# A change to a kernel

A Trainium2 kernel in Tile for eight cores. Each change is traced through the code before it is run; then its result is given, and at the end why.

## The inputs

From the reference program:

~~~python
kernel_name = 'mk_prb_d1_jaxref_r4_87a0d9'
~~~

The reference program's inputs, by name, type and shape, before any split over the cores:

~~~text
L0_attn_x: bfloat16 [2, 2048, 256]
L0_attn_Wq: bfloat16 [256, 256]
L0_attn_bq: bfloat16 [256]
L0_attn_Wk: bfloat16 [256, 256]
L0_attn_bk: bfloat16 [256]
L0_attn_Wv: bfloat16 [256, 256]
L0_attn_bv: bfloat16 [256]
L0_attn_Wo: bfloat16 [256, 256]
L0_attn_bo: bfloat16 [256]
L0_attn_relative_k: bfloat16 [511, 16]
L0_attn_relative_v: bfloat16 [511, 16]
L0_ffn_router_w: bfloat16 [8, 256]
L0_ffn_gate_w: bfloat16 [8, 256, 512]
L0_ffn_gate_b: bfloat16 [8, 512]
L0_ffn_up_w: bfloat16 [8, 256, 512]
L0_ffn_up_b: bfloat16 [8, 512]
L0_ffn_down_w: bfloat16 [8, 512, 256]
L0_ffn_down_b: bfloat16 [8, 256]
~~~

## The kernel

This version passes the check below. Parts that the changes do not touch are left out, as marked.

~~~python
import numpy as np
import concourse.bass as bass
from concourse import mybir
BF = mybir.dt.bfloat16
F32 = mybir.dt.float32
I32 = mybir.dt.int32
ALU = mybir.AluOpType
ACT = mybir.ActivationFunctionType
AX = mybir.AxisListType
ENG = mybir.EngineType
NB = 16
NCH = 8
UMIN = -796
TW = 1308
WMIN = -831
A1W = 768
NW1 = 448
NW2 = 708
EXT = 1535
E_PRO = 4
SUM_LO, SUM_HI = 1e-25, 1e25
def input_shard_spec():
    return {"L0_attn_x": ("core_a", None, None)}
def band_kind(c, rb):
    lo, hi = 256 * c, 256 * c + 255
    if rb * 128 - hi > 255:
        return 1
    if rb * 128 + 127 - lo < -766:
        return -1
    return 0
def consts():
    parts = []
    parts.append(np.eye(128))
    bc = np.zeros((128, 128))
# ... lines 35 to 48 stand in the diff
    for q in range(128):
        k, h2 = q % 32, (q // 32) % 2
        for kind in range(3):
# ... lines 52 to 57 stand in the diff
    parts.append(m8)
    parts.append(np.ones((128, 1)))
    return np.concatenate(parts, axis=1).astype(np.float32)
def kernel(tc, ins, outs):
    nc = tc.nc
    out = outs[0]
    x = ins["L0_attn_x"]
    q64 = (nc.sync.partition_id() % 4) * 64
    relk = ins["L0_attn_relative_k"]
    relv = ins["L0_attn_relative_v"]
    CT = nc.inline_tensor(consts(), name="consts_tab")
    per_cm = tc.sbuf_pool(name="per", bufs=1)
    per = per_cm.__enter__()
    work_cm = tc.sbuf_pool(name="work", bufs=2)
    work = work_cm.__enter__()
    dram_cm = tc.tile_pool(name="dram", bufs=1, space=bass.MemoryType.DRAM)
    dram = dram_cm.__enter__()
    w_cm = tc.sbuf_pool(name="wts", bufs=2)
    wpool = w_cm.__enter__()
    pro_cm = tc.sbuf_pool(name="pro", bufs=1)
    pro = pro_cm.__enter__()
    pp_cm = tc.psum_pool(name="pp", bufs=8)
    pp = pp_cm.__enter__()
    xo = per.tile([128, 4, 256], BF, name="xo")
# ... lines 82 to 88 stand in the diff
        wsb[nme] = pro.tile([128, 2, 256], BF, name="w_" + nme)
    xb = pro.tile([128, NB, 256], BF, name="xb")
    def load_w(nme):
        nc.sync.dma_start(out=wsb[nme][:], in_=ins["L0_attn_" + nme].rearrange("(o p) d -> p o d", p=128))
    load_w("Wq")
    nc.sync.dma_start(out=xb[:, 0:4], in_=x[0, 0:512].rearrange("(b p) d -> p b d", p=128))
    load_w("Wk")
    for i in range(1, 4):
        nc.sync.dma_start(out=xb[:, 4 * i:4 * i + 4], in_=x[0, 512 * i:512 * i + 512].rearrange("(b p) d -> p b d", p=128))
    load_w("Wv")
    rel8 = pro.tile([8, 2, 16], BF, name="rel8")
    rel2 = pro.tile([2, 16], BF, name="rel2")
    for a, t in ((0, 0), (1, 510)):
        nc.scalar.dma_start(out=rel8[:, a], in_=relk[t:t + 1].to_broadcast([8, 16]))
        nc.scalar.dma_start(out=rel2[a:a + 1], in_=relk[t:t + 1])
    bqp = pro.tile([8, 2, 16], BF, name="bqp")
# ... lines 105 to 110 stand in the diff
    nc.sync.dma_start(out=gub[:, 0], in_=ins["L0_ffn_gate_b"].rearrange("e (f p) -> (e f) p", p=128))
    nc.sync.dma_start(out=gub[:, 1], in_=ins["L0_ffn_up_b"].rearrange("e (f p) -> (e f) p", p=128))
    rk_sb = pro.tile([128, 4, 16], BF, name="rk_sb")
    nc.sync.dma_start(out=rk_sb[:, 0:3], in_=relk[0:384].rearrange("(t p) k -> p t k", p=128))
    nc.sync.dma_start(out=rk_sb[0:127, 3], in_=relk[384:511])
    bv3 = pro.tile([128, 256], BF, name="bv3")
    nc.sync.dma_start(out=bv3[:], in_=ins["L0_attn_bv"][:].unsqueeze(0).to_broadcast([128, 256]))
    rv2 = pro.tile([128, 2, 16], BF, name="rv2")
    for a, t in ((0, 0), (1, 510)):
        nc.sync.dma_start(out=rv2[:, a], in_=relv[t:t + 1].to_broadcast([128, 16]))
    experts = {}
    def load_expert(e):
        gw = wpool.tile([128, 2, 512], BF, name="gw")
        uw = wpool.tile([128, 2, 512], BF, name="uw")
        dw = wpool.tile([128, 4, 256], BF, name="dw")
        nc.sync.dma_start(out=gw[:], in_=ins["L0_ffn_gate_w"][e].rearrange("(k p) f -> p k f", p=128))
        nc.sync.dma_start(out=uw[:], in_=ins["L0_ffn_up_w"][e].rearrange("(k p) f -> p k f", p=128))
        nc.sync.dma_start(out=dw[:], in_=ins["L0_ffn_down_w"][e].rearrange("(k p) f -> p k f", p=128))
        experts[e] = (gw, uw, dw)
    load_expert(0)
    ext_v = dram.tile([EXT, 16], BF, name="ext_v")
    nc.sync.dma_start(out=ext_v[0:257], in_=relv[0:1].to_broadcast([257, 16]))
    nc.sync.dma_start(out=ext_v[257:768], in_=relv[:, :])
    nc.sync.dma_start(out=ext_v[768:1279], in_=relv[:, :])
    nc.sync.dma_start(out=ext_v[1279:1535], in_=relv[510:511].to_broadcast([256, 16]))
    load_expert(1)
    load_w("Wo")
    dbo = pro.tile([9, 256], BF, name="dbo")
    nc.sync.dma_start(out=dbo[0:8], in_=ins["L0_ffn_down_b"][:, :])
# ... lines 140 to 156 stand in the diff
        mv = pro.tile([128, n, 2], F32, name="mv%d" % n, bufs=3)
        for j in range(n):
            st = pro.tile([128, 6], F32, name="bnst", bufs=4)
            nc.vector.bn_stats(st[:], src[:, j])
            nc.vector.bn_aggr(mv[:, j], st[:])
        ve = pro.tile([128, n], F32, name="ve%d" % n, bufs=3)
        nc.vector.tensor_scalar_add(ve[:], mv[:, :, 1], 1e-5)
        rs = pro.tile([128, n], F32, name="rs%d" % n, bufs=3)
        nc.gpsimd.tensor_tensor(rs[:], ve[:], eps[:].to_broadcast([128, n]), op=ALU.pow)
        nm = pro.tile([128, n], F32, name="nm%d" % n, bufs=3)
        nc.vector.scalar_tensor_tensor(nm[:], mv[:, :, 0], -1.0, rs[:], ALU.mult, ALU.mult)
        return mv, rs, nm
    def psum(shape, dt=F32):
        return pp.tile(shape, dt, name="pp")
    mvo, rso, nmo = ln_stats(xo, 4)
    xn_o = pro.tile([128, 4, 256], BF, name="xn_o")
    for t in range(4):
        nc.vector.tensor_scalar(xn_o[:, t], xo[:, t], mvo[:, t, 0:1], rso[:, t:t + 1], ALU.subtract, ALU.mult)
    xnT = per.tile([128, 2, 512], BF, name="xnT")
    pt = psum([128, 2, 512], BF)
    for kt in range(2):
        for t in range(4):
            nc.tensor.transpose(pt[:, kt, 128 * t:128 * t + 128], xn_o[:, t, 128 * kt:128 * kt + 128], ident)
    nc.scalar.copy(xnT[:], pt[:])
    def wT(nme):
        pt = psum([128, 2, 256], BF)
        for o in range(2):
            for kt in range(2):
                nc.tensor.transpose(pt[:, kt, 128 * o:128 * o + 128], wsb[nme][:, o, 128 * kt:128 * kt + 128], ident)
        return pt
    rp = pro.tile([2, 8, 16], BF, name="rp")
    nc.vector.tensor_copy(rp[:], rel2[:].unsqueeze(1).to_broadcast([2, 8, 16]))
    bqd = pro.tile([8, 2, 2, 32], F32, name="bqd")
    nc.vector.memset(bqd[:], 0.0)
    bqr = pro.tile([8, 2, 2, 16], F32, name="bqr")
    nc.vector.tensor_tensor(bqr[:], bqp[:].unsqueeze(2).to_broadcast([8, 2, 2, 16]), rel8[:].unsqueeze(1).to_broadcast([8, 2, 2, 16]), op=ALU.mult)
    bqs = pro.tile([8, 2, 2], F32, name="bqs")
    nc.vector.reduce_sum(bqs[:], bqr[:], axis=AX.X)
    for a in range(2):
        nc.vector.tensor_copy(bqd[:, a, :, 0:16], bqp[:])
        nc.vector.tensor_copy(bqd[:, a, :, 16:20:2], bqs[:])
# ... lines 198 to 214 stand in the diff
    nc.vector.tensor_copy(rcol[:], ptb[:])
# ... lines 216 to 222 stand in the diff
    wvT = pro.tile([128, 2, 256], BF, name="wvT")
    nc.gpsimd.memset(wkP[:], 0.0)
    nc.gpsimd.memset(wqP[:], 0.0)
    pt = wT("Wq")
    v = pt[:].rearrange("p a (h k) -> p (a h) k", h=16)
    nc.vector.tensor_copy(wqP[:].rearrange("p a h k -> p (a h) k")[:, :, 0:16], v)
    nc.scalar.copy(wqR[:].rearrange("p a h r k -> p (a h) r k"), v.unsqueeze(2).to_broadcast([128, 32, 2, 16]))
    pr = psum([128, 2, 16, 2])
    for kt in range(2):
        for o in range(2):
            nc.tensor.matmul(pr[:, kt, 8 * o:8 * o + 8], wsb["Wq"][:, o, 128 * kt:128 * kt + 128], Rsel[:], start=True, stop=True)
    nc.vector.tensor_copy(wqP[:].rearrange("p a h k -> p (a h) k")[:, :, 16:20:2], pr[:].rearrange("p a h v -> p (a h) v"))
    pt = wT("Wk")
    nc.vector.tensor_copy(wkP[:].rearrange("p a h k -> p (a h) k")[:, :, 0:16], pt[:].rearrange("p a (h k) -> p (a h) k", h=16))
# ... lines 237 to 244 stand in the diff
            for hf in range(2):
                rhs = xnT[:, kt].rearrange("p (c f l) -> p c f l", c=8, f=2)[:, :, hf, :]
# ... lines 247 to 254 stand in the diff
        nc.tensor.transpose(pt[:, 128 * t:128 * t + n], rk_sb[0:n, t], ident[0:n, 0:n])
    extT = pro.tile([16, EXT + 1], BF, name="extT")
    nc.vector.tensor_copy(extT[:, 257:768], pt[:, 0:511])
    nc.vector.tensor_copy(extT[:, 768:1279], pt[:, 0:511])
    nc.vector.tensor_copy(extT[:, 0:257], pt[:, 0:1].to_broadcast([16, 257]))
    nc.vector.tensor_copy(extT[:, 1279:1536], pt[:, 510:511].to_broadcast([16, 257]))
    ext_k = dram.tile([16, EXT + 1], BF, name="ext_k")
    nc.sync.dma_start(out=ext_k[:], in_=extT[:])
    T = per.tile([128, TW], BF, name="T")
    for hf in range(2):
        for i in range(4):
            r0 = 64 * hf + 16 * i
            nc.sync.dma_start(out=T[r0:r0 + 16, :], in_=ext_k[:, bass.ds(227 - 32 * hf - i - q64, TW)])
    Kb = per.tile([128, 4, 2048], BF, name="Kb")
    Km = per.tile([128, 4, 2048], BF, name="Km")
    Vb = per.tile([128, NB, 288], BF, name="Vb")
    Vl = per.tile([128, 8, 288], BF, name="Vl")
    Vh = per.tile([128, 12, 288], BF, name="Vh")
    for vt in (Vb, Vh, Vl):
        nc.gpsimd.memset(vt[:, :, 16:272:17], 1.0)
        nc.gpsimd.memset(vt[:, :, 272:288], 1.0)
    bvl = bv3[:].rearrange("p (h k) -> p h k", h=16)
    rvb = [rv2[:, a].unsqueeze(1).to_broadcast([128, 16, 16]) for a in range(2)]
    def vview(vt, k):
        return vt[:, k, 0:272].rearrange("p (h k) -> p h k", h=16)[:, :, 0:16]
    for g4 in range(4):
        mv, rs, nm = ln_stats(xb[:, 4 * g4:4 * g4 + 4], 4)
        xn = pro.tile([128, 4, 256], BF, name="xn", bufs=2)
        for j in range(4):
            if j < 3:
                nc.scalar.activation(xn[:, j], xb[:, 4 * g4 + j], ACT.Identity, bias=nm[:, j:j + 1], scale=rs[:, j:j + 1])
            else:
                nc.gpsimd.tensor_scalar(xn[:, j], xb[:, 4 * g4 + j], mv[:, j, 0:1], rs[:, j:j + 1], ALU.subtract, ALU.mult)
        xbT = pro.tile([128, 2, 512], BF, name="xbT", bufs=2)
        pt = psum([128, 2, 512], BF)
        for kt in range(2):
            for j in range(4):
                nc.tensor.transpose(pt[:, kt, 128 * j:128 * j + 128], xn[:, j, 128 * kt:128 * kt + 128], ident)
        nc.vector.tensor_copy(xbT[:], pt[:])
        cs = slice(512 * g4, 512 * g4 + 512)
        for tt in range(4):
            pk = psum([128, 512])
            for kt in range(2):
                nc.tensor.matmul(pk[:], wkP[:, kt, 4 * tt:4 * tt + 4, :].rearrange("p h k -> p (h k)"), xbT[:, kt], start=kt == 0, stop=kt == 1)
            nc.scalar.activation(Kb[:, tt, cs], pk[:], ACT.Identity, bias=kbias[:, tt:tt + 1], scale=0.25)
        nc.sync.dma_start(out=Km[64:128, :, cs], in_=Kb[0:64, :, cs])
        nc.sync.dma_start(out=Km[0:64, :, cs], in_=Kb[64:128, :, cs])
        for j in range(4):
            rb = 4 * g4 + j
            pv = psum([128, 256])
            for kt in range(2):
                nc.tensor.matmul(pv[:], xbT[:, kt, 128 * j:128 * j + 128], wvT[:, kt], start=kt == 0, stop=kt == 1)
            nc.vector.tensor_tensor(vview(Vb, rb), pv[:].rearrange("p (h k) -> p h k", h=16), bvl, op=ALU.add)
            if rb >= 4:
                nc.gpsimd.tensor_tensor(vview(Vh, rb - 4), vview(Vb, rb), rvb[1], op=ALU.add)
    Qb = per.tile([128, 8, 8, 16, 4], BF, name="Qb")
    for h in range(16):
        pq = psum([128, 8, 8, 2])
        for kt in range(2):
            for hf in range(2):
                for j in range(2):
                    rhs = xnT[:, kt].rearrange("p (c f g j i) -> p c f g j i", c=8, f=2, g=8, j=2)[:, :, hf, :, j, :]
                    r0 = 64 * hf + 32 * j
                    nc.tensor.matmul(pq[r0:r0 + 32], wqR[:, kt, h].rearrange("p r k -> p (r k)"), rhs, start=kt == 0, stop=kt == 1)
        for j in range(2):
            nc.vector.scalar_tensor_tensor(
                Qb[:, :, :, h, 2 * j:2 * j + 2].rearrange("p c g i -> p (c g) i"), pq[:].rearrange("p c g i -> p (c g) i"), bias[:, 16 + h:17 + h],
                mq[:, 2 * j:2 * j + 2].unsqueeze(1).to_broadcast([128, 64, 2]), ALU.add, ALU.mult)
    pt = psum([128, 64], BF)
    for a in range(2):
        nc.tensor.transpose(pt[:, 32 * a:32 * a + 32], gub[:, a], ident[0:32, 0:32])
    gu = per.tile([128, 64], F32, name="gu")
    nc.vector.tensor_copy(gu[:], pt[:])
    gbh = per.tile([128, 32], F32, name="gbh")
    nc.vector.tensor_scalar_mul(gbh[:], gu[:, 0:32], 0.5)
    xnf = pro.tile([128, 4, 256], F32, name="xnf")
    for t in range(4):
        nc.gpsimd.tensor_scalar(xnf[:, t], xo[:, t], mvo[:, t, 0:1], rso[:, t:t + 1], ALU.subtract, ALU.mult)
    xnTf = pro.tile([128, 2, 512], F32, name="xnTf")
    for kt in range(2):
        pt = psum([128, 512])
        for t in range(4):
            nc.tensor.transpose(pt[:, 128 * t:128 * t + 128], xnf[:, t, 128 * kt:128 * kt + 128], identf)
        nc.scalar.copy(xnTf[:, kt], pt[:])
# ... lines 339 to 341 left out
    pt = psum([128, 2, 8])
    for kt in range(2):
        nc.tensor.transpose(pt[:, kt], rwf[:, 128 * kt:128 * kt + 128], identf[0:8, 0:8])
    nc.vector.tensor_copy(rwT[:], pt[:])
    pw = per.tile([128, 4, 8], F32, name="pw")
    lg = pro.tile([128, 4, 8], F32, name="lg")
    pt = psum([128, 4, 8])
    for t in range(4):
        for kt in range(2):
            nc.tensor.matmul(pt[:, t], xnTf[:, kt, 128 * t:128 * t + 128], rwT[:, kt], start=kt == 0, stop=kt == 1)
# ... lines 352 to 356 left out
    nc.vector.tensor_tensor(ex[:], lg[:], top[:, :, 0:1].to_broadcast([128, 4, 8]), op=ALU.subtract)
    nc.scalar.activation(ex[:], ex[:], ACT.Exp)
    mk = pro.tile([128, 4, 8], F32, name="mk")
    nc.vector.tensor_tensor(mk[:], lg[:], top[:, :, 1:2].to_broadcast([128, 4, 8]), op=ALU.is_ge)
    z = pro.tile([128, 4, 2], F32, name="z")
    nc.vector.reduce_sum(z[:, :, 0:1], ex[:], axis=AX.X)
    nc.vector.tensor_tensor(ex[:], ex[:], mk[:], op=ALU.mult)
    nc.vector.reduce_sum(z[:, :, 1:2], ex[:], axis=AX.X)
    den = pro.tile([128, 4, 1], F32, name="den")
    nc.vector.scalar_tensor_tensor(den[:], z[:, :, 0:1], 1e-9, z[:, :, 1:2], ALU.mult, ALU.add)
    nc.vector.reciprocal(den[:], den[:])
    pf = pro.tile([128, 4, 9], F32, name="pf")
    nc.vector.memset(pf[:], 1.0)
    nc.vector.tensor_tensor(pf[:, :, 0:8], ex[:], den[:].to_broadcast([128, 4, 8]), op=ALU.mult)
    nc.vector.tensor_scalar_mul(pw[:], pf[:, :, 0:8], 0.5)
    dbf = pro.tile([9, 256], F32, name="dbf")
    nc.vector.tensor_copy(dbf[:], dbo[:])
    y = per.tile([128, 4, 256], F32, name="y")
    pfT = pro.tile([9, 4, 128], F32, name="pfT")
    pt = psum([9, 4, 128])
    for t in range(4):
        nc.tensor.transpose(pt[:, t], pf[:, t], identf)
    nc.vector.tensor_copy(pfT[:], pt[:])
    for t in range(4):
        pt = psum([128, 256])
        nc.tensor.matmul(pt[:], pfT[:, t], dbf[:], start=True, stop=True)
        nc.vector.tensor_tensor(y[:, t], pt[:], xo[:, t], op=ALU.add)
    woc = pro.tile([128, 2, 16, 32], BF, name="woc")
    nc.gpsimd.memset(woc[:], 0.0)
    nc.gpsimd.tensor_copy(woc[:].rearrange("p o h k -> p (o h) k")[:, :, 0:16], wsb["Wo"][:].rearrange("p o (h k) -> p (o h) k", h=16))
    woP = per.tile([128, 4, 256], BF, name="woP")
    pt = psum([128, 4, 256], BF)
    for hb in range(4):
        for o in range(2):
# ... lines 391 to 429 stand in the diff
    evf = ext_v[:].rearrange("a k -> (a k)")
    def load_A(dst, w0, n):
        base = evf[bass.ds((192 + w0 - q64) * 16, n * 16)]
        src = bass.AP(base.tensor, base.offset, [[16, 128], [1, n * 16]], runtime_checks=base.runtime_checks, dep_tracking_offset=base.dep_tracking_offset)
        nc.sync.dma_start(out=dst, in_=src)
    A1 = per.tile([128, NW1 * 16], BF, name="A1")
    load_A(A1[:], A1W, NW1)
    pp_cm.__exit__(None, None, None)
    pro_cm.__exit__(None, None, None)
    late_cm = tc.sbuf_pool(name="late", bufs=1, reuse_waits="tile")
# ... lines 440 to 459 stand in the diff
            for hf in range(2):
                K = Kb if p % 2 == hf else Km
# ... lines 462 to 468 stand in the diff
                u = 128 * rb - 256 * c - 4 * g - UMIN
                for hf in range(2):
                    nc.tensor.matmul(
                        s[:, hf, :, 4 * g:4 * g + 4], T[64 * hf:64 * hf + 64, u:u + 128],
# ... lines 473 to 545 stand in the diff
        pc = misc([1, 1])
        nc.tensor.matmul(pc[:], ok[:, 1:2], onesf, start=True, stop=True)
        cnt = work.tile([1, 1], I32, name="cnt")
# ... lines 549 to 601 stand in the diff
            nc.vector.tensor_tensor(yo[:, t], y[:, t], yat[:, t], op=ALU.add)
        every = late.tile([128, 8, n * 256], BF, name="every%d" % n)
        with tc.collective(replica_groups=[list(range(8))], shared_outs=[every[:]], sems=1) as cc:
            (recv,) = cc.sems
            cc.remote_dma_broadcast_einops(every[:], yo[:, ts[0]:ts[0] + n].rearrange("p t d -> p (t d)"), remote_sem=recv, repeat="R p f -> S p R f")
            cc.wait_inc(recv, 16, acquire=[every[:]])
        ov = out[:, :, :].rearrange("b (t c q r) d -> b t c r q d", t=4, c=2, q=4)
        k = 0
        for i, t in enumerate(ts):
            for ch in range(2):
                for b in range(2):
# ... lines 613 to 648 stand in the diff
        cm.__exit__(None, None, None)
~~~

## The check

Each version is built for the chip and then run in the instruction-level simulator with its race detector on. The run must end, and the outputs must be finite and agree with the reference within bounds. A version can fail by a data race, a semaphore race, a deadlock, NaN or inf, wrong values, a read of memory that it has not written, or a refusal by the build. The simulator fills memory that was never written with NaN and refuses most reads of bytes that still belong to an earlier tile. Tile gives a tile its slot at its first write; tiles of one tag take their slots in the order in which the code first writes them, while other ready work may be reordered; a deadlock over slots is found when the kernel is built.

## Change 1, to the kernel above

~~~diff
--- before.py
+++ after.py
@@ -35,14 +35,14 @@
     for m in range(128):
         bc[32 * (m // 32) + 16, m] = 1.0
     parts.append(bc)
-    s = np.zeros((128, 4, 32))
+    s = np.zeros((128, 2, 32))
     for q in range(128):
-        s[q, q // 32, q % 16] = 1.0
-    parts.append(s.reshape(128, 128))
-    mr = np.zeros((128, 2))
+        s[q, q // 64, q % 16] = 1.0
+    parts.append(s.reshape(128, 64))
+    mr = np.zeros((128, 4))
     mq = np.zeros((128, 4))
     for q in range(128):
-        mr[q, 1 - (q % 32) // 16] = 1.0
+        mr[q, 3 - (q % 64) // 16] = 1.0
         mq[q, (q % 64) // 16] = 1.0
     parts += [mr, mq]
     mk = np.zeros((128, 3, 2))
@@ -52,6 +52,12 @@
             if k < 16 or (kind == 0 and k == 16) or (kind == 2 and k == 18):
                 mk[q, kind, h2] = 1.0
     parts.append(mk.reshape(128, 6))
+    m32 = np.zeros((128, 2))
+    for q in range(128):
+        for a in range(2):
+            if q % 32 < 16 or q % 32 == 16 + 2 * a:
+                m32[q, a] = 1.0
+    parts.append(m32)
     m8 = np.zeros((128, 8))
     for q in range(128):
         m8[q, q // 16] = 1.0
@@ -82,7 +88,7 @@
     for ch in range(2):
         src = x[0].rearrange("(t c r) d -> c r t d", t=4, c=2, r=256)[ch]
         nc.sync.dma_start(out=xo[64 * ch:64 * ch + 64], in_=src[bass.ds(q64, 64)])
-    cf = per.tile([128, 405], F32, name="cf")
+    cf = per.tile([128, 345], F32, name="cf")
     nc.scalar.dma_start(out=cf[:], in_=CT[:, :])
     wsb = {}
     for nme in ("Wq", "Wk", "Wv", "Wo"):
@@ -105,6 +111,8 @@
     nc.scalar.dma_start(out=bqp[:], in_=ins["L0_attn_bq"].rearrange("(t h k) -> t h k", t=8, h=2))
     bkk = pro.tile([4, 4, 16], BF, name="bkk")
     nc.scalar.dma_start(out=bkk[:], in_=ins["L0_attn_bk"].rearrange("(t h k) -> t h k", t=4, h=4))
+    bq44 = pro.tile([4, 4, 16], BF, name="bq44")
+    nc.scalar.dma_start(out=bq44[:], in_=ins["L0_attn_bq"].rearrange("(t h k) -> t h k", t=4, h=4))
     bq16 = pro.tile([16, 16], BF, name="bq16")
     nc.scalar.dma_start(out=bq16[:], in_=ins["L0_attn_bq"].rearrange("(h k) -> h k", h=16))
     gub = pro.tile([32, 2, 128], BF, name="gub")
@@ -140,17 +148,18 @@
     nc.sync.dma_start(out=dbo[8:9], in_=ins["L0_attn_bo"][:].unsqueeze(0))
     rw = pro.tile([8, 256], BF, name="rw")
     nc.sync.dma_start(out=rw[:], in_=ins["L0_ffn_router_w"][:, :])
-    cb = per.tile([128, 405], BF, name="cb")
+    cb = per.tile([128, 345], BF, name="cb")
     nc.vector.tensor_copy(cb[:], cf[:])
     identf = cf[:, 0:128]
     ident = cb[:, 0:128]
     bcb = cb[:, 128:256]
-    ssel = cb[:, 256:384].rearrange("p (j m) -> p j m", j=4)
-    mr = cb[:, 384:386]
-    mq = cb[:, 386:390]
-    mkf = cf[:, 390:396].rearrange("p (k h) -> p k h", k=3)
-    m8 = cf[:, 396:404]
-    onesf = cf[:, 404:405]
+    ssel = cb[:, 256:320].rearrange("p (j m) -> p j m", j=2)
+    mr = cb[:, 320:324]
+    mq = cb[:, 324:328]
+    mkf = cf[:, 328:334].rearrange("p (k h) -> p k h", k=3)
+    m32 = cf[:, 334:336]
+    m8 = cf[:, 336:344]
+    onesf = cf[:, 344:345]
     eps = per.tile([128, 1], F32, name="eps")
     nc.vector.memset(eps[:], -0.5)
     def ln_stats(src, n):
@@ -198,17 +207,25 @@
     bkd = pro.tile([4, 4, 32], F32, name="bkd")
     nc.vector.memset(bkd[:], 4.0)
     nc.vector.tensor_copy(bkd[:, :, 0:16], bkk[:])
+    bqf = pro.tile([4, 4, 32], F32, name="bqf")
+    nc.vector.memset(bqf[:], 0.0)
+    nc.vector.tensor_copy(bqf[:, :, 0:16], bq44[:])
+    bqr4 = pro.tile([4, 4, 2, 16], F32, name="bqr4")
+    nc.vector.tensor_tensor(bqr4[:], bq44[:].unsqueeze(2).to_broadcast([4, 4, 2, 16]), rel8[0:4].unsqueeze(1).to_broadcast([4, 4, 2, 16]), op=ALU.mult)
+    bqs4 = pro.tile([4, 4, 2], F32, name="bqs4")
+    nc.vector.reduce_sum(bqs4[:], bqr4[:], axis=AX.X)
+    nc.vector.tensor_copy(bqf[:, :, 16:20:2], bqs4[:])
     bq4 = pro.tile([16, 8, 16], F32, name="bq4")
     nc.vector.tensor_copy(bq4[:], bq16[:].unsqueeze(1).to_broadcast([16, 8, 16]))
     ptf = psum([128, 32])
     nc.tensor.transpose(ptf[:, 0:8], bqd[:].rearrange("t a h k -> t (a h k)"), identf[0:8, 0:8])
     nc.tensor.transpose(ptf[:, 8:12], bkd[:].rearrange("t h k -> t (h k)"), identf[0:4, 0:4])
+    nc.tensor.transpose(ptf[:, 12:16], bqf[:].rearrange("t h k -> t (h k)"), identf[0:4, 0:4])
     nc.tensor.transpose(ptf[:, 16:32], bq4[:].rearrange("h r k -> h (r k)"), identf[0:16, 0:16])
     ptb = psum([128, 2], BF)
     nc.tensor.transpose(ptb[:], rp[:].rearrange("t h k -> t (h k)"), ident[0:2, 0:2])
     bias = per.tile([128, 32], F32, name="bias")
-    nc.vector.tensor_copy(bias[:, 0:12], ptf[:, 0:12])
-    nc.vector.tensor_copy(bias[:, 16:32], ptf[:, 16:32])
+    nc.vector.tensor_copy(bias[:], ptf[:])
     kbias = per.tile([128, 4], F32, name="kbias")
     nc.vector.tensor_scalar_mul(kbias[:], bias[:, 8:12], 0.25)
     rcol = pro.tile([128, 2], F32, name="rcol")
@@ -216,7 +233,7 @@
     Rsel = pro.tile([128, 8, 2], BF, name="Rsel")
     nc.vector.tensor_tensor(Rsel[:], m8.unsqueeze(2).to_broadcast([128, 8, 2]), rcol[:].unsqueeze(1).to_broadcast([128, 8, 2]), op=ALU.mult)
     bm = pro.tile([128, 6, 8], F32, name="bm")
-    nc.vector.tensor_tensor(bm[:], bias[:, 0:8].unsqueeze(1).to_broadcast([128, 6, 8]), cf[:, 390:396].unsqueeze(2).to_broadcast([128, 6, 8]), op=ALU.mult)
+    nc.vector.tensor_tensor(bm[:], bias[:, 0:8].unsqueeze(1).to_broadcast([128, 6, 8]), cf[:, 328:334].unsqueeze(2).to_broadcast([128, 6, 8]), op=ALU.mult)
     wqP = pro.tile([128, 2, 16, 32], BF, name="wqP")
     wkP = pro.tile([128, 2, 16, 32], BF, name="wkP")
     wqR = pro.tile([128, 2, 16, 2, 16], BF, name="wqR")
@@ -237,8 +254,8 @@
     pt = wT("Wv")
     nc.scalar.copy(wvT[:], pt[:])
     Qk = per.tile([128, 8, 8, 2, 32], BF, name="Qk")
-    Ql = per.tile([128, 8, 4, 2, 32], BF, name="Ql")
-    Qh = per.tile([128, 8, 6, 2, 32], BF, name="Qh")
+    Qm = per.tile([128, 8, 8, 2, 32], BF, name="Qm")
+    Qf = per.tile([128, 2, 4, 512], BF, name="Qf")
     for p in range(8):
         pq = psum([128, 8, 32])
         for kt in range(2):
@@ -247,8 +264,14 @@
                 nc.tensor.matmul(pq[64 * hf:64 * hf + 64], wqP[:, kt, 2 * p:2 * p + 2].rearrange("p h k -> p (h k)"), rhs, start=kt == 0, stop=kt == 1)
         for h2 in range(2):
             nc.vector.tensor_scalar(Qk[:, p, :, h2, :], pq[:], bias[:, p:p + 1], mkf[:, 1, h2:h2 + 1], ALU.add, ALU.mult)
-            nc.scalar.activation(Qh[:, p, :, h2, :], pq[:, 0:6], ACT.Identity, bias=bm[:, 4 + h2, p:p + 1], scale=mkf[:, 2, h2:h2 + 1])
-            nc.scalar.activation(Ql[:, p, :, h2, :], pq[:, 4:8], ACT.Identity, bias=bm[:, h2, p:p + 1], scale=mkf[:, 0, h2:h2 + 1])
+            nc.scalar.activation(Qm[:, p, 0:8:2, h2, :], pq[:, 0:8:2], ACT.Identity, bias=bm[:, 4 + h2, p:p + 1], scale=mkf[:, 2, h2:h2 + 1])
+            nc.scalar.activation(Qm[:, p, 1:8:2, h2, :], pq[:, 1:8:2], ACT.Identity, bias=bm[:, h2, p:p + 1], scale=mkf[:, 0, h2:h2 + 1])
+    for hb in range(4):
+        pq = psum([128, 512])
+        for kt in range(2):
+            nc.tensor.matmul(pq[:], wqP[:, kt, 4 * hb:4 * hb + 4].rearrange("p h k -> p (h k)"), xnT[:, kt], start=kt == 0, stop=kt == 1)
+        for a in range(2):
+            nc.vector.tensor_scalar(Qf[:, a, hb], pq[:], bias[:, 12 + hb:13 + hb], m32[:, a:a + 1], ALU.add, ALU.mult)
     pt = psum([16, 512], BF)
     for t in range(4):
         n = 128 if t < 3 else 127
@@ -391,39 +414,39 @@
             nc.tensor.transpose(pt[:, hb, 128 * o:128 * o + 128], woc[:, o, 4 * hb:4 * hb + 4, :].rearrange("p h k -> p (h k)"), ident)
     nc.vector.tensor_copy(woP[:], pt[:])
     hts = {}
-    def ffn_up(e, f, pm):
+    def ffn_up(e, f, pm, t0, n):
         gw, uw, _ = experts[e]
-        if f == 0:
+        if f == 0 and t0 == 0:
             hts[e] = work.tile([128, 4, 512], BF, name="hT", bufs=1)
         hT = hts[e]
-        pg = pm([128, 512])
-        for kt in range(2):
-            nc.tensor.matmul(pg[:], gw[:, kt, 128 * f:128 * f + 128], xnT[:, kt], start=kt == 0, stop=kt == 1)
-        pu = pm([128, 512])
-        for kt in range(2):
-            nc.tensor.matmul(pu[:], uw[:, kt, 128 * f:128 * f + 128], xnT[:, kt], start=kt == 0, stop=kt == 1)
+        pgu = [pm([128, 512]), pm([128, 512])] if n == 512 else [pm([128, 2, 256])] * 2
+        pg, pu = (pgu[0][:], pgu[1][:]) if n == 512 else (pgu[0][:, 0], pgu[0][:, 1])
+        for w, po in ((gw, pg), (uw, pu)):
+            for kt in range(2):
+                nc.tensor.matmul(po, w[:, kt, 128 * f:128 * f + 128], xnT[:, kt, t0:t0 + n], start=kt == 0, stop=kt == 1)
+        j = 4 * e + f
         th = work.tile([128, 512], BF, name="th")
-        j = 4 * e + f
-        nc.scalar.activation(th[:], pg[:], ACT.Tanh, bias=gbh[:, j:j + 1], scale=0.5)
-        t1 = work.tile([128, 512], BF, name="t1")
-        nc.gpsimd.tensor_scalar_add(t1[:], th[:], 1.0)
+        nc.scalar.activation(th[:, 0:n], pg, ACT.Tanh, bias=gbh[:, j:j + 1], scale=0.5)
+        ub = work.tile([128, 512], BF, name="ub")
+        nc.vector.tensor_scalar_add(ub[:, 0:n], pu, gu[:, 32 + j:33 + j])
         a1 = work.tile([128, 512], BF, name="a1")
-        nc.vector.scalar_tensor_tensor(a1[:], pg[:], gu[:, j:j + 1], t1[:], ALU.add, ALU.mult)
-        nc.vector.scalar_tensor_tensor(hT[:, f], pu[:], gu[:, 32 + j:33 + j], a1[:], ALU.add, ALU.mult)
+        nc.vector.scalar_tensor_tensor(a1[:, 0:n], pg, gu[:, j:j + 1], ub[:, 0:n], ALU.add, ALU.mult)
+        nc.vector.scalar_tensor_tensor(hT[:, f, t0:t0 + n], th[:, 0:n], 1.0, a1[:, 0:n], ALU.add, ALU.mult)
     def ffn_down(e, tp, pm):
         dw = experts[e][2]
         hT = hts[e]
-        for t in (2 * tp, 2 * tp + 1):
-            pd = pm([128, 256])
+        pd = pm([128, 2, 256])
+        for i in range(2):
+            t = 2 * tp + i
             for f in range(4):
-                nc.tensor.matmul(pd[:], hT[:, f, 128 * t:128 * t + 128], dw[:, f], start=f == 0, stop=f == 3)
-            nc.vector.scalar_tensor_tensor(y[:, t], pd[:], pw[:, t, e:e + 1], y[:, t], ALU.mult, ALU.add)
-    def ffn_quanta(e, pm):
-        return [lambda f=f: ffn_up(e, f, pm) for f in range(4)] + [lambda tp=tp: ffn_down(e, tp, pm) for tp in range(2)]
+                nc.tensor.matmul(pd[:, i], hT[:, f, 128 * t:128 * t + 128], dw[:, f], start=f == 0, stop=f == 3)
+            nc.vector.scalar_tensor_tensor(y[:, t], pd[:, i], pw[:, t, e:e + 1], y[:, t], ALU.mult, ALU.add)
+    def ffn_quanta(e, pm, n):
+        return [lambda f=f, t0=t0: ffn_up(e, f, pm, t0, n) for t0 in range(0, 512, n) for f in range(4)] + [lambda tp=tp: ffn_down(e, tp, pm) for tp in range(2)]
     for e in range(E_PRO):
         if e >= 2:
             load_expert(e)
-        for qn in ffn_quanta(e, psum):
+        for qn in ffn_quanta(e, psum, 512):
             qn()
     for rb in range(8):
         nc.gpsimd.tensor_tensor(vview(Vl, rb), vview(Vb, rb), rvb[0], op=ALU.add)
@@ -440,20 +463,24 @@
     late = late_cm.__enter__()
     ps_s_cm = tc.psum_pool(name="ps_s", bufs=2)
     ps_s = ps_s_cm.__enter__()
-    ps_v_cm = tc.psum_pool(name="ps_v", bufs=2)
+    ps_v_cm = tc.psum_pool(name="ps_v", bufs=1)
     ps_v = ps_v_cm.__enter__()
-    ps_m_cm = tc.psum_pool(name="ps_m", bufs=2)
+    ps_m_cm = tc.psum_pool(name="ps_m", bufs=1)
     ps_m = ps_m_cm.__enter__()
     A2 = late.tile([128, NW2 * 16], BF, name="A2")
     load_A(A2[:], 0, NW2)
     yat = late.tile([128, 4, 256], F32, name="yat")
     yo = late.tile([128, 4, 256], BF, name="yo")
-    rng = late.tile([128, NCH, 2], F32, name="rng")
+    rng = late.tile([128, 4, 2], F32, name="rng")
     def misc(shape, dt=F32):
         return ps_m.tile(shape, dt, name="m")
-    def scores(c, rb):
+    def far(cc, rb):
+        ks = [band_kind(2 * cc + a, rb) for a in range(2)]
+        return ks[0] if ks[0] == ks[1] else 0
+    def scores_band(c, rb):
         kind = band_kind(c, rb)
-        Q, c0 = ((Ql, c - 4), (Qk, c), (Qh, c))[kind + 1]
+        assert kind == 0 or (kind == 1) == (c % 2 == 0)
+        Q = Qm if kind else Qk
         s = ps_s.tile([128, 2, 16, 32], F32, name="s")
         sf = s[:].rearrange("p f h l -> p f (h l)")
         for p in range(8):
@@ -462,7 +489,7 @@
                 nc.tensor.matmul(
                     sf[:, hf, 64 * p:64 * p + 64],
                     K[64 * hf:64 * hf + 64, p // 2, 128 * rb:128 * rb + 128],
-                    Q[64 * hf:64 * hf + 64, p, c0].rearrange("p a b -> p (a b)"),
+                    Q[64 * hf:64 * hf + 64, p, c].rearrange("p a b -> p (a b)"),
                     start=p == 0, stop=p == 7 and kind != 0, skip_group_check=True)
         if kind == 0:
             for g in range(8):
@@ -473,73 +500,147 @@
                         Qb[64 * hf:64 * hf + 64, c, g].rearrange("p h i -> p (h i)"),
                         start=False, stop=g == 7, skip_group_check=True)
         return s
-    def soft(s, name="P", bufs=8):
-        P = late.tile([128, 2, 16, 32], BF, name=name, bufs=bufs)
-        nc.scalar.activation(P[:].rearrange("p f h l -> p (f h l)"), s[:].rearrange("p f h l -> p (f h l)"), ACT.Exp)
+    def scores_far(cc, rb, jp):
+        a = 0 if far(cc, rb) < 0 else 1
+        s = ps_s.tile([128, 2, 4, 128], F32, name="s")
+        for hb in range(4):
+            for j2 in range(2):
+                r0 = 32 * (2 * jp + j2)
+                nc.tensor.matmul(s[:, j2, hb], Kb[r0:r0 + 32, hb, 128 * rb:128 * rb + 128], Qf[r0:r0 + 32, a, hb, 128 * cc:128 * cc + 128],
+                                 start=hb == 0, stop=hb == 3, skip_group_check=True, tile_position=(r0, 0))
+        return s
+    def flat(ap):
+        return ap.rearrange("p a b c -> p (a b c)")
+    def step_scores(cc, rb, use):
+        for i in range(2):
+            use(i, scores_far(cc, rb, i) if far(cc, rb) else scores_band(2 * cc + i, rb))
+    def step_exp(cc, rb, name="P", bufs=4):
+        P = late.tile([128, 2, 1024], BF, name=name, bufs=bufs)
+        step_scores(cc, rb, lambda i, s: nc.scalar.activation(P[:, i], flat(s[:]), ACT.Exp))
         return P
-    def pv_unit(c, rb, P, avr):
-        kind = band_kind(c, rb)
-        V, k0 = ((Vl, rb), (Vb, rb), (Vh, rb - 4))[kind + 1]
+    def alloc_acc():
+        return ps_v.tile([128, 512], F32, name="av"), [ps_v.tile([128, 512], F32, name="ar%d" % i) for i in range(2)]
+    bands = [[rb for rb in range(NB) if band_kind(c, rb) == 0] for c in range(NCH)]
+    def step_pv(cc, rb, P, acc):
+        av, ar = acc
+        f = far(cc, rb)
         for h in range(16):
             ct, hb = h % 4, h // 4
-            nc.tensor.matmul(avr[32 * ct:32 * ct + 32, 64 * hb:64 * hb + 64], V[:, k0, 17 * h:17 * h + 32], P[:, :, h, :],
-                             start=rb == 0 and hb == 0, stop=False, skip_group_check=True)
-        if kind == 0:
-            for m in range(8):
-                for j in range(4):
-                    l0 = 16 * j + 2 * m
-                    w = 128 * rb - 256 * c - l0 - 1 - WMIN
-                    At, w = (A1, w - A1W) if w >= A1W else (A2, w)
-                    nc.tensor.matmul(avr[32 * j:32 * j + 32, 256 + 32 * m:256 + 32 * m + 32], At[:, 16 * w:16 * w + 32],
-                                     P[:, j // 2, :, l0 % 32:l0 % 32 + 2],
-                                     start=False, stop=False, skip_group_check=True)
-    ats = {}
-    def fin1(c, avr):
-        o2 = work.tile([128, 8, 16, 2], BF, name="o2")
-        nc.vector.tensor_tensor(o2[:].rearrange("p m h i -> p (m h) i"), avr[:, 256:512].rearrange("p (a i) -> p a i", i=2), mr.unsqueeze(1).to_broadcast([128, 128, 2]), op=ALU.mult)
-        return o2
-    def fin2(c, avr, o2):
-        for hb in range(4):
+            if f:
+                V, k0 = (Vl, rb) if f < 0 else (Vh, rb - 4)
+                runs = [(V, k0, P[:].rearrange("p i n -> p (i n)")[:, 512 * ct + 128 * hb:512 * ct + 128 * hb + 128], 0, 128)]
+            else:
+                ks = [band_kind(2 * cc + i, rb) for i in range(2)]
+                Pv = P[:].rearrange("p i (f h l) -> p i f h l", f=2, h=16)
+                if ks[0] == ks[1]:
+                    runs = [(Vb, rb, Pv.rearrange("p i f h l -> p (i f) h l")[:, :, h, :], 0, 128)]
+                else:
+                    runs = []
+                    for i in range(2):
+                        V, k0 = ((Vl, rb), (Vb, rb), (Vh, rb - 4))[ks[i] + 1]
+                        runs.append((V, k0, Pv[:, i, :, h, :], 64 * i, 64))
+            for V, k0, rhs, o, n in runs:
+                nc.tensor.matmul(av[32 * ct:32 * ct + 32, 128 * hb + o:128 * hb + o + n], V[:, k0, 17 * h:17 * h + 32], rhs,
+                                 start=rb == 0 and hb == 0 and o == 0, stop=False, skip_group_check=True)
+        for i in range(2):
+            c = 2 * cc + i
+            if band_kind(c, rb) == 0:
+                Pv = P[:, i].rearrange("p (f h l) -> p f h l", f=2, h=16)
+                for g in range(8):
+                    for hf in range(2):
+                        w = 128 * rb - 256 * c - 32 * hf - 4 * g - 3 - WMIN
+                        At, w = (A1, w - A1W) if w >= A1W else (A2, w)
+                        nc.tensor.matmul(ar[i][64 * hf:64 * hf + 64, 64 * g:64 * g + 64], At[:, 16 * w:16 * w + 64], Pv[:, hf, :, 4 * g:4 * g + 4],
+                                         start=rb == bands[c][0] and g == 0, stop=rb == bands[c][-1], skip_group_check=True)
+    def finish_steps(cc, acc):
+        av, ar = acc
+        st = {}
+        o2 = work.tile([128, 2, 8, 16, 4], BF, name="o2", bufs=1)
+        for i in range(2):
+            nc.vector.tensor_tensor(o2[:, i].rearrange("p g h i -> p (g h) i"), ar[i][:].rearrange("p (a i) -> p a i", i=4), mr.unsqueeze(1).to_broadcast([128, 128, 4]), op=ALU.mult)
+        def fin2():
+            for hb in range(4):
+                for hf in range(2):
+                    for ct in range(4):
+                        h = 4 * hb + ct
+                        for i in range(2):
+                            o = 128 * hb + 64 * i + 32 * hf
+                            nc.tensor.matmul(av[32 * ct:32 * ct + 32, o:o + 32], ssel[:, hf], o2[:, i, :, h, :], start=False, stop=True, skip_group_check=True)
+            hi = work.tile([128, 512], BF, name="hi", bufs=1)
+            nc.vector.tensor_copy(hi[:], av[:])
+            lo = work.tile([128, 512], BF, name="lo", bufs=1)
+            nc.vector.tensor_tensor(lo[:], av[:], hi[:], op=ALU.subtract)
+            st["hl"] = hi, lo
+        def fin3():
+            pb = misc([128, 512])
+            nc.tensor.matmul(pb[:], bcb, st["hl"][0][:], start=True, stop=False)
+            nc.tensor.matmul(pb[:], bcb, st["hl"][1][:], start=False, stop=True)
+            rc = work.tile([128, 512], F32, name="rc", bufs=1)
+            nc.vector.reciprocal(rc[:], pb[:])
+            st["at"] = work.tile([128, 4, 128], BF, name="at", bufs=1)
+            nc.vector.tensor_tensor(st["at"][:].rearrange("p b l -> p (b l)"), av[:], rc[:], op=ALU.mult)
+            nc.vector.reduce_max(rng[:, cc, 0:1], rc[:], axis=AX.X)
+            nc.vector.tensor_reduce(rng[:, cc, 1:2], rc[:], axis=AX.X, op=ALU.min)
+        def fin4():
+            py = misc([128, 256])
+            for hb in range(4):
+                nc.tensor.matmul(py[:], st["at"][:, hb], woP[:, hb], start=hb == 0, stop=hb == 3)
+            nc.vector.tensor_copy(yat[:, cc], py[:])
+        return [fin2, fin3, fin4]
+    mrow = dram.tile([NCH, 1024], BF, name="mrow")
+    def redo(cc):
+        mxt = late.tile([128, 2, 1024], BF, name="Pg", bufs=1)
+        mx = mxt[:].rearrange("p i (f h l) -> p i f h l", f=2, h=16)
+        for rb in range(NB):
+            def upd(i, s):
+                if far(cc, rb):
+                    for j2 in range(2):
+                        for k in range(2):
+                            for hf in range(2):
+                                d = mx[:, k, hf, 2 * i + j2:16:4, :]
+                                v = s[:, j2, :, 64 * k + 32 * hf:64 * k + 32 * hf + 32]
+                                if rb == 0:
+                                    nc.vector.tensor_copy(d, v)
+                                else:
+                                    nc.vector.tensor_tensor(d, v, d, op=ALU.max)
+                else:
+                    d, v = flat(mx[:, i]), flat(s[:])
+                    if rb == 0:
+                        nc.vector.tensor_copy(d, v)
+                    else:
+                        nc.vector.tensor_tensor(d, v, d, op=ALU.max)
+            step_scores(cc, rb, upd)
+        for k in range(2):
+            c = 2 * cc + k
+            m8t = work.tile([128, 8], F32, name="m8t", bufs=1)
+            pt = misc([128, 1024], BF)
+            mf = flat(mx[:, k])
+            for b in range(8):
+                nc.tensor.transpose(pt[:, 128 * b:128 * b + 128], mf[:, 128 * b:128 * b + 128], ident)
+            nc.vector.reduce_max(m8t[:], pt[:].rearrange("p (k r) -> p k r", k=8), axis=AX.X)
+            mn = work.tile([128, 8], BF, name="mn", bufs=1)
+            nc.vector.tensor_scalar_mul(mn[:], m8t[:], -1.0)
+            nc.sync.dma_start(out=mrow[c].rearrange("(b p) -> p b", p=128), in_=mn[:])
+            src = mrow[c:c + 1].rearrange("o (f p a l) -> o f p a l", f=2, p=8, a=2)
+            for hf in range(2):
+                for h2 in range(2):
+                    r = 32 * (2 * hf + h2) + 17
+                    for Q in (Qk, Qm):
+                        nc.sync.dma_start(out=Q[r:r + 1, :, c, h2, :], in_=src[:, hf, :, h2, :])
+            srcf = mrow[c:c + 1].rearrange("o (f b j l) -> o f b j l", f=2, b=4, j=4)
             for j in range(4):
-                for ct in range(4):
-                    h = 4 * hb + ct
-                    nc.tensor.matmul(avr[32 * ct:32 * ct + 32, 64 * hb + 16 * j:64 * hb + 16 * j + 16], ssel[:, j], o2[:, :, h, :],
-                                     start=False, stop=True, skip_group_check=True)
-        hi = work.tile([128, 256], BF, name="hi")
-        nc.vector.tensor_copy(hi[:], avr[:, 0:256])
-        lo = work.tile([128, 256], BF, name="lo")
-        nc.vector.tensor_tensor(lo[:], avr[:, 0:256], hi[:], op=ALU.subtract)
-        return hi, lo
-    def fin3(c, avr, hl, tag):
-        pb = misc([128, 256])
-        nc.tensor.matmul(pb[:], bcb, hl[0][:], start=True, stop=False)
-        nc.tensor.matmul(pb[:], bcb, hl[1][:], start=False, stop=True)
-        rc = work.tile([128, 256], F32, name="rc")
-        nc.vector.reciprocal(rc[:], pb[:])
-        if c % 2 == 0:
-            ats[c // 2] = work.tile([128, 4, 2, 64], BF, name="at" + tag)
-        nc.vector.tensor_tensor(ats[c // 2][:, :, c % 2], avr[:, 0:256].rearrange("p (b l) -> p b l", b=4), rc[:].rearrange("p (b l) -> p b l", b=4), op=ALU.mult)
-        nc.vector.reduce_max(rng[:, c, 0:1], rc[:], axis=AX.X)
-        nc.vector.tensor_reduce(rng[:, c, 1:2], rc[:], axis=AX.X, op=ALU.min)
-    def fin4(c):
-        t = c // 2
-        py = misc([128, 256])
-        for hb in range(4):
-            nc.tensor.matmul(py[:], ats[t][:, hb].rearrange("p c l -> p (c l)"), woP[:, hb], start=hb == 0, stop=hb == 3)
-        nc.vector.tensor_copy(yat[:, t], py[:])
-    def finish_steps(c, avr, tag=""):
-        st = {}
-        steps = [lambda: st.update(hl=fin2(c, avr, st["o2"])), lambda: fin3(c, avr, st["hl"], tag)]
-        if c % 2 == 1:
-            steps.append(lambda: fin4(c))
-        st["o2"] = fin1(c, avr)
-        return steps
-    mrow = dram.tile([NCH, 1024], BF, name="mrow")
-    def guard(cs):
-        n = len(cs)
+                for hf in range(2):
+                    for a in range(2):
+                        nc.sync.dma_start(out=Qf[32 * j + 17:32 * j + 18, a, :, 64 * c + 32 * hf:64 * c + 32 * hf + 32], in_=srcf[:, hf, :, j, :])
+        acc = alloc_acc()
+        for rb in range(NB):
+            step_pv(cc, rb, step_exp(cc, rb, "Pg", 1), acc)
+        for stp in finish_steps(cc, acc):
+            stp()
+    def guard(ccs):
         mm = work.tile([128, 2], F32, name="mm")
-        nc.vector.reduce_max(mm[:, 0:1], rng[:, cs[0]:cs[-1] + 1, 0], axis=AX.X)
-        nc.vector.tensor_reduce(mm[:, 1:2], rng[:, cs[0]:cs[-1] + 1, 1], axis=AX.X, op=ALU.min)
+        nc.vector.reduce_max(mm[:, 0:1], rng[:, ccs[0]:ccs[-1] + 1, 0], axis=AX.X)
+        nc.vector.tensor_reduce(mm[:, 1:2], rng[:, ccs[0]:ccs[-1] + 1, 1], axis=AX.X, op=ALU.min)
         ok = work.tile([128, 2], F32, name="ok")
         nc.vector.tensor_scalar(ok[:, 0:1], mm[:, 0:1], 1.0 / SUM_LO, None, ALU.is_le)
         nc.vector.scalar_tensor_tensor(ok[:, 1:2], mm[:, 1:2], 1.0 / SUM_HI, ok[:, 0:1], ALU.is_ge, ALU.mult)
@@ -549,53 +650,8 @@
         nc.vector.tensor_copy(cnt[:], pc[:])
         rv = nc.values_load(cnt[0:1, 0:1], min_val=0, max_val=128)
         with tc.If(rv < 128):
-            for c in cs:
-                mx = late.tile([128, 1024], F32, name="mx")
-                for rb in range(NB):
-                    s = scores(c, rb)
-                    sv = s[:].rearrange("p f h l -> p (f h l)")
-                    if rb == 0:
-                        nc.vector.tensor_copy(mx[:], sv)
-                    else:
-                        nc.vector.tensor_tensor(mx[:], sv, mx[:], op=ALU.max)
-                m8t = work.tile([128, 8], F32, name="m8t")
-                for half in range(2):
-                    pt = misc([128, 512])
-                    for k in range(4):
-                        nc.tensor.transpose(pt[:, 128 * k:128 * k + 128], mx[:, 512 * half + 128 * k:512 * half + 128 * k + 128], identf)
-                    nc.vector.reduce_max(m8t[:, 4 * half:4 * half + 4], pt[:].rearrange("p (k r) -> p k r", k=4), axis=AX.X)
-                mn = work.tile([128, 8], BF, name="mn")
-                nc.vector.tensor_scalar_mul(mn[:], m8t[:], -1.0)
-                nc.sync.dma_start(out=mrow[c].rearrange("(b p) -> p b", p=128), in_=mn[:])
-                for hf in range(2):
-                    for h2 in range(2):
-                        r = 32 * (2 * hf + h2) + 17
-                        src = mrow[c:c + 1].rearrange("o (f p a l) -> o f p a l", f=2, p=8, a=2)[:, hf, :, h2, :]
-                        for kind, (Q, c0) in enumerate(((Ql, c - 4), (Qk, c), (Qh, c))):
-                            if any(band_kind(c, rb) == kind - 1 for rb in range(NB)):
-                                nc.sync.dma_start(out=Q[r:r + 1, :, c0, h2, :], in_=src)
-                avr = ps_v.tile([128, 512], F32, name="avr")
-                for rb in range(NB):
-                    pv_unit(c, rb, soft(scores(c, rb), "Pg", 1), avr)
-                for stp in finish_steps(c, avr, "g"):
-                    stp()
-    units = [(c, rb) for c in range(NCH) for rb in range(NB)]
-    fillers = []
-    for e in range(E_PRO, 8):
-        fillers += [lambda e=e: load_expert(e)] + ffn_quanta(e, misc)
-    todo = []
-    Ps = {}
-    avrs = {}
-    def fill():
-        if todo:
-            todo.pop(0)()
-        if fillers:
-            f = fillers.pop(0)
-            f()
-            if f.__defaults__ and len(f.__defaults__) == 1 and len(fillers) % 7 == 6:
-                fillers.pop(0)()
-    evs = []
-    every_b = [None]
+            for cc in ccs:
+                redo(cc)
     def combine_and_send(ts):
         n = len(ts)
         for t in ts:
@@ -613,36 +669,42 @@
                     eng = (nc.sync, nc.scalar)[k % 2] if n == 1 else nc.sync
                     k += 1
                     eng.dma_start(out=ov[b, t, ch], in_=every[64 * ch:64 * ch + 64, 4 * b:4 * b + 4, 256 * i:256 * i + 256])
-    def S(k):
-        if k < 128:
-            Ps[k] = soft(scores(*units[k]))
+    fillers = []
+    for e in range(E_PRO, 8):
+        qs = ffn_quanta(e, misc, 256)
+        fillers += [lambda e=e, q0=qs[0]: (load_expert(e), q0())] + qs[1:]
+    todo = []
+    pvq = []
+    accs = {}
     man_cm = tc.manual_schedule(engines={ENG.PE, ENG.Activation})
     man_cm.__enter__()
-    S(0)
-    S(1)
-    for g in range(32):
-        S(4 * g + 2)
-        S(4 * g + 3)
-        fill()
-        S(4 * g + 4)
-        S(4 * g + 5)
-        for k in range(4 * g, 4 * g + 4):
-            c, rb = units[k]
+    def drain_pv(keep, most):
+        while len(pvq) > keep and most > 0 and not todo:
+            cc, rb, P = pvq.pop(0)
             if rb == 0:
-                avrs[c] = ps_v.tile([128, 512], F32, name="avr")
-            pv_unit(c, rb, Ps.pop(k), avrs[c])
-        if g % 4 == 3:
-            todo += finish_steps(g // 4, avrs[g // 4])
-        if g == 27:
+                accs[cc] = alloc_acc()
+            step_pv(cc, rb, P, accs[cc])
+            most -= 1
+            if rb == NB - 1:
+                todo.extend(finish_steps(cc, accs[cc]))
+    for k in range(64):
+        cc, rb = k // NB, k % NB
+        pvq.append((cc, rb, step_exp(cc, rb)))
+        if todo:
+            todo.pop(0)()
+            if k > 48 and not todo:
+                guard([0, 1, 2])
+        drain_pv(1, 2)
+        if fillers:
+            fillers.pop(0)()
+        if k == 53:
             while fillers:
                 fillers.pop(0)()
-            while todo:
-                todo.pop(0)()
-            guard([0, 1, 2, 3, 4, 5])
             combine_and_send([0, 1, 2])
+    drain_pv(0, 9)
     while todo:
         todo.pop(0)()
-    guard([6, 7])
+    guard([3])
     combine_and_send([3])
     man_cm.__exit__(None, None, None)
     for cm in (ps_m_cm, ps_v_cm, ps_s_cm, late_cm, w_cm, dram_cm, work_cm, per_cm):
~~~

### Trace

1. The diff, hunk by hunk.
- `consts`: `s` 128→64 columns, `mr` 2→4, new `m32` (2).
- `cf`/`cb` 405→345 columns, with slices moved.
- New `bq44`, `bqf`, `bqr4`, `bqs4`, and a transpose into `ptf[:, 12:16]`.
- `Ql`/`Qh` become `Qm` and `Qf`.
- FFN: `ub` replaces `t1`, and at n=256 gate and up halves share a bank.
- PSUM pools: `ps_v` and `ps_m` at bufs=1, tags `av`, `ar0`, `ar1`.
- Scores, PV and finish work per pair of chunks `cc`.
- The redo branch and the main loop are rewritten.

2. Constants. The widths 128+128+64+4+4+6+2+8+1 sum to 345. The slices 256:320, 320:324, 324:328, 328:334, 334:336, 336:344 and 344:345 follow the append order; `bm` uses `cf[:, 328:334]`. Agrees.

3. Bias. `bias[:]` now copies all of `ptf[:]`. Transposes write 0:8, 8:12, 12:16 and 16:32, so no unwritten column is read. `bqf` is zeroed, then 0:16 gets bq, and 16 and 18 get `bqs4`, shape [4,4,2]. `bq44` arrives by its own DMA. Closed.

4. Does `Qf` match `Kb`? `Kb[:, tt]` comes from `wkP[:, kt, 4*tt:4*tt+4]`, so head 4·hb+ct sits at partitions 32·ct. `Qf[:, a, hb]` uses the same slice of `wqP`, whose rows 16 and 18 are written from `pr` earlier. `m32` keeps row 16 for a=0 and row 18 for a=1, matching mask kinds 0 and 2; `scores_far` picks a=0 when far is negative. K rows from 16 up are 4·0.25=1, and other Q rows are zero. Same scores as before.

5. `Qm` by parity. Even c uses mask kind 2, odd c kind 0. When a pair differs, the even (lower) chunk reaches kind 1 first and the odd chunk reaches −1 first. Chunk 0 is band for rb 0..3 and kind 1 from rb 4 (512−255=257). Chunk 7 is −1 through rb 7 (896+127−1792=−769) and band from 8. The assert holds.

6. PSUM space. `s` takes 4 KiB = 2 banks, times 2 = 4. `av`, `ar0`, `ar1` take 3 and `m` takes 1. Eight banks, exact.

7. Can far matmuls from different row tiles share a bank? `s[:, j2, hb]` puts j2 in its own bank, with row tile 32·(2·jp+j2). For jp=0, tiles 0 and 32 go to banks 0 and 1; jp=1 uses the other `s` slot. One bank sees one row tile until `Exp` has read it. `start=hb==0` clears the bank's bits, and hb 1..3 overwrite with their bits clear, as the Trainium skill's PSUM page describes. K=32 at starts 0/32/64/96 is a legal tile start.

8. PV into `av`. Far P: `P[:, jp]` holds (j2, hb, 128), so head offset is 512·ct+128·hb, exactly the slice used. Band P: (f h l), giving columns 64i+32f+l. Start fires for rb 0, hb 0, o 0, once per quadrant ct; the o=64 run then finds clear bits and overwrites. `Vl` takes rb 0..7, `Vh` rb−4≥0, and `17*h+32` reaches 287 of 288. In bounds.

9. The `ar` windows. `w = 128*rb - 256*c - 32*hf - 4*g - 3 + 831`. The largest band offset is 384: w=1212, minus 768 is 444, ending at 448 words, exactly `NW1`. The smallest is −768: 831−768−32−28−3=0. Offset 0 gives 768..828, all in `A1`; offset −128 tops out at 700, ending at 704 of 708 in `A2`. `mr` selects step 3−i, which restores −l. The hf halves occupy disjoint quadrants, each started at the first band rb, g=0. Correct.

10. Finish. `o2[:, i, :, h, :]` is [128,8,4], columns 4g+i = l; the target `128*hb+64*i+32*hf` matches. `ssel[q, q//64, q%16]` sums the right rows. `at[:, hb]` is [128,128] in token order. `rng` has four entries, indexed by cc; guard slices 0:3 and 3:4.

11. FFN with one bank. gate finishes (kt 0,1) before up's start clears bits; data stays and nothing accumulates afterwards. ACT reads `pg` while PE or DVE touches the same bank? They lie within one tile, and Tile serializes same-bank pairs of two engines inside a tensor. `ffn_down` with `pd[:, i]` is the same case: group 0 is stopped before group 1 starts. The math (pg+b)(pu+b)(1+th) is kept, with one PSUM input per DVE instruction.

12. Slots of `P`, bufs=4. k=16: queue [15,16], PV 15 issued, three todos appended. k=17 fin2, k=18 fin3, k=19 `P19` is written (P15's slot, already consumed), then fin4, then PV 16 and 17. k=20 takes P16's slot, issued at 19. No exp comes ahead of the PV that frees its slot on PE. `av` for the next pair is written only after `not todo`, so fin2 and fin3 precede it. No cycle.

13. Guard timing. k=48 issues PV 47; fin4 falls at k=51, and guard([0,1,2]) runs before PV 48, so redo's `av`/`ar` tiles come before pair 3's. `Pg` differs from `P`; `mxt` and redo's P share `Pg` sequentially. Fillers number 4·10=40, gone by k=39, so `y` is ready at k=53. After the loop, PV 63, the todos and guard([3]) follow. Redo indices: `mx` slice `2*i+j2:16:4` is [128,4,32], equal to v; row 17 gets the negated max in `Qk`, `Qm`, `Qf`. mrow order (f h l) agrees with both source views.

14. SBUF in bytes, padded to 32.
- per: xo 2048, cf 1408, cb 704, eps 32, xnT 2048, bias/kbias 160, Qk+Qm+Qf 24576, T 2624, Kb+Km 32768, V's 20736, Qb 8192, gu/gbh 384, pw 128, y 4096, woP 2048, A1 14336 = 116288.
- work: hT 4096, th/ub/a1 6144, finish tiles 7168, small 256 = 17664.
- wts: 12288.
- late: A2 22656, P 16384, Pg 4096, yat 4096, yo 2048, rng 32, every 16384 = 65696.
- Total 211936 against about 212,800 (about 208 KiB): about 900 bytes remain. The left-out lines 339–341 and 352–356 could add a little if they allocate from `per`; they are not visible. It fits on the printed lines.

15. Weighing. No fault was found. The riskiest new access is the four-row-tile write in `scores_far`, closed by `s[:, j2, hb]` giving each row tile its own bank. The tight SBUF total and the explicit `tile_position` are the remaining risks. The forecast is that the version passes.

Verdict before the run: it passes the check (chance of passing: 80 in 100).

### Result

The version passed the check.

## Why change 1 passed

A near version deadlocked:

~~~text
concourse.bass_interp.DeadlockException: Deadlock detected!
Tile av_7025 (needed by I-6231, BassTileConditionalBlock from kernel.py::652) is waiting for a slot of tag 'av' (without tag= or offset=, a tile's tag is its name) of pool 'ps_v' (bufs=1); all of that tag's slots are held by av_6055.
If the tiles on a line above must be live at the same time, raise bufs= for their tag or give some of them another tag.
Core 0, ins I-13074, InstTensorTensor from kernel.py::658 deadlocked waiting for instruction I-8153, InstTensorCopy from kernel.py::588 to complete in instruction I-13074
[cut]
~~~

From that version to this one:

~~~diff
--- before.py
+++ after.py
@@ -680,5 +680,5 @@
     man_cm.__enter__()
     def drain_pv(keep, most):
-        while len(pvq) > keep and most > 0 and not (todo and len(todo) > 1):
+        while len(pvq) > keep and most > 0 and not todo:
             cc, rb, P = pvq.pop(0)
             if rb == 0:
@@ -693,4 +693,6 @@
         if todo:
             todo.pop(0)()
+            if k > 48 and not todo:
+                guard([0, 1, 2])
         drain_pv(1, 2)
         if fillers:
@@ -699,5 +701,4 @@
             while fillers:
                 fillers.pop(0)()
-            guard([0, 1, 2])
             combine_and_send([0, 1, 2])
     drain_pv(0, 9)
~~~

The place most likely to break is the single accumulator slot: `ps_v` has `bufs=1`, while `redo` calls `alloc_acc()` inside the `If`. Any pair's `av` still open when the guard is reached holds that slot.

The near version drained while `todo` held one step. At k=48 PV 47 queues three steps. At k=50, after fin3, one remains, so PV 48 opens pair 3's accumulator. `guard([0, 1, 2])` ran at k=53, and pair 3's last reads of `av` come only after the loop. The message says it: `av_7025`, needed by conditional block I-6231, waits while `av_6055` holds all slots of tag `av` with bufs=1. The message does not name the pair, but the code order does: when `guard([0, 1, 2])` is reached at k=53, pairs 0 to 2 have had their last reads of `av`, so only pair 3's accumulator is still open.

Here `and not todo` keeps PV 48 back until k=51. There fin4 empties `todo`, and `if k > 48 and not todo: guard([0, 1, 2])` stands before `drain_pv(1, 2)`. Redo's tiles are therefore first written before pair 3's, and `ar0` and `ar1` follow the same order. The last guard runs after every step is finished.

The deciding rule is stated in the check and the message: tiles of one tag take slots in code order, and a held slot is not given twice. The earlier kernel was protected by emptying `todo` before its guard.

The trace in hindsight. The forecast was right. Step 13 decided it, with k=51 for fin4 and the guard before PV 48; step 12 gave the matching order for ordinary pairs. Recounting steps 2, 6, 9 and 14 gives the same 345 columns, 8 banks, windows ending at 448 and 704, and 211936 bytes. One clause of step 8 is false, without effect on the forecast: at rb=0 no pair is mixed (pairs 0 and 1 are band in both chunks, pairs 2 and 3 are far), so no `o=64` run follows the start with its bits clear. The start matmul covers 128 columns, `hb` 1..3 overwrite, and every `o=64` run comes at a later rb and accumulates. Step 15 ranked `scores_far` as the riskiest access rather than the accumulator order, although step 13 had closed the latter. Step 14 left lines 339–341 and 352–356 open; the build's success settles that the space sufficed. The run also settles that `tile_position` in `scores_far` is accepted. Neither result says anything about a run on the chip (not run).

To carry over. When accumulators drop to one buffer per tag and a conditional block allocates from the same tags, check by loop index that the block is issued after the previous accumulator's last read and before the next one's first write.
